# A change to a kernel

A Trainium2 kernel in raw Bass for eight cores. Each change is traced through the code before it is run; then its result is given, and at the end why.

## The inputs

From the reference program:

~~~python
kernel_name = 'mk_recurrent_d1_jaxref_2048_cbf732'
def setup_inputs(seed: int = 0):
    np.random.seed(seed)
    _w = jnp.asarray
    def _L0_attn_setup():
        import jax, jax.numpy as jnp
        import numpy as np
        D_MODEL = 2048
        NHEAD = 16
        LN_EPS = 1e-05
        key = jax.random.key(seed)
        ks = jax.random.split(key, 6)
        scale = 1.0 / np.sqrt(D_MODEL)
        return {'x': jax.random.normal(ks[0], (4, 4096, D_MODEL), dtype=jnp.float32), 'Wq': jax.random.normal(ks[1], (D_MODEL, D_MODEL), dtype=jnp.float32) * scale, 'Wv': jax.random.normal(ks[2], (D_MODEL, D_MODEL), dtype=jnp.float32) * scale, 'Wg': jax.random.normal(ks[3], (D_MODEL, D_MODEL), dtype=jnp.float32) * scale, 'Wo': jax.random.normal(ks[4], (D_MODEL, D_MODEL), dtype=jnp.float32) * scale, 'beta': jnp.full((NHEAD,), -0.2, dtype=jnp.float32), 'ln_g': jnp.ones((D_MODEL,), dtype=jnp.float32), 'ln_b': jnp.zeros((D_MODEL,), dtype=jnp.float32)}
    _L0_attn_in = _L0_attn_setup()
    def _L0_ffn_setup():
        import jax, jax.numpy as jnp
        import numpy as np
        DIM = 2048
        INNER = 4 * DIM
        EPS = 1e-05
        def simple_rms_norm(x):
            d = x.shape[-1]
            n = jnp.linalg.norm(x, axis=-1, keepdims=True)
            return x / jnp.maximum(n, 1e-12) * jnp.sqrt(jnp.asarray(d, x.dtype))
        def activation_quant(x):
            scale = 127.0 / jnp.clip(jnp.max(jnp.abs(x), axis=-1, keepdims=True), EPS)
            return jnp.clip(jnp.round(x * scale), -128, 127) / scale
        def weight_quant(w):
            scale = 1.0 / jnp.clip(jnp.mean(jnp.abs(w)), EPS)
            return jnp.clip(jnp.round(w * scale), -1, 1) / scale
        def ste(x, q):
            return x + jax.lax.stop_gradient(q - x)
        def bitlinear158(x, w):
            xn = simple_rms_norm(x)
            xq = ste(xn, activation_quant(xn))
            wq = ste(w, weight_quant(w))
            return jnp.einsum('bsi,oi->bso', xq, wq)
        key = jax.random.key(seed)
        k1, k2, k3 = jax.random.split(key, 3)
        x = jax.random.normal(k1, (4, 2048, DIM), dtype=jnp.float32)
        w1 = jax.random.normal(k2, (INNER, DIM), dtype=jnp.float32) * DIM ** (-0.5)
        w2 = jax.random.normal(k3, (DIM, INNER), dtype=jnp.float32) * INNER ** (-0.5)
        return {'x': x, 'w1': w1, 'w2': w2}
    _L0_ffn_in = _L0_ffn_setup()
    _d = {
        "L0_attn_x": _L0_attn_in["x"],
        "L0_attn_Wq": _L0_attn_in["Wq"],
        "L0_attn_Wv": _L0_attn_in["Wv"],
        "L0_attn_Wg": _L0_attn_in["Wg"],
        "L0_attn_Wo": _L0_attn_in["Wo"],
        "L0_attn_beta": _L0_attn_in["beta"],
        "L0_attn_ln_g": _L0_attn_in["ln_g"],
        "L0_attn_ln_b": _L0_attn_in["ln_b"],
        "L0_ffn_w1": _L0_ffn_in["w1"],
        "L0_ffn_w2": _L0_ffn_in["w2"],
    }
    _x0 = _d["L0_attn_x"]
    _d["L0_attn_x"] = jax.random.normal(jax.random.fold_in(jax.random.key(seed), 1), (2, 16384, 2048), dtype=_x0.dtype)
    del _x0
    return _d
~~~

## The kernel

This version passes the check below. Parts that the changes do not touch are left out, as marked.

~~~python
import numpy as np
import ml_dtypes
import concourse.bass as bass
import concourse.mybir as mybir
from concourse.bass_utils import run_bass_kernel_spmd
from contextlib import ExitStack
F32 = mybir.dt.float32
BF16 = mybir.dt.bfloat16
FP8 = mybir.dt.float8e4
I32 = mybir.dt.int32
AF = mybir.ActivationFunctionType
ALU = mybir.AluOpType
AX = mybir.AxisListType
D = 2048
INNER = 8192
NCORE = 8
TOK = 4096
PREF = 12288
NPT = PREF // 128
NT = 512
LN_EPS = 1e-5
SQD = 45.254833995939045
SQI = 90.50966799187809
Q, GV, GG, GO = 0, 1, 2, 3
# ... lines 25 to 33 left out
        self.sem, self.n, self.table = sem, 0, table
    def up(self, *name, k=1):
        self.n += k
        if name:
            self.table[name] = self.n
        return k
    def mark(self, *name):
        self.table[name] = self.n
    def at(self, *name):
        return self.table.get(name, 1)
# ... lines 44 to 47 left out
def abs_share(st, s):
# ... lines 49 to 55 stand in the diff
    return [k for k in range(12, 25) if slot_step(k) == s]
# ... lines 57 to 66 stand in the diff
    return share(QUANT_SHARE[st], s)
# ... lines 68 to 97 left out
    for qd, first in ((6, 8), (7, 24)):
# ... lines 99 to 113 left out
def _program(nc, tables):
    def dt(name, shape, dtyp, kind):
        return nc.dram_tensor(name, shape, dtyp, kind=kind).ap()
    x_d = dt("xr", [TOK, D], F32, "ExternalInput")
    xT_d = dt("xT", [8, 16, 128, NT], F32, "ExternalInput")
# ... lines 119 to 133 left out
    with ExitStack() as ctx:
        base = (nc.sbuf_base + 63) // 64 * 64
        spot = [0]
        def at(name, width, dtyp, off):
            return nc.alloc_sbuf_tensor_at(name, [128, width], dtyp, offset=base + off)
        OX, OY, ORING, OZ = 0, 65536, 131072, 147456
        OXT, OROW, OMACC, OBG, OQST, OP, OSM = 163840, 172032, 176128, 178176, 194560, 198656, 206848
        xn = at("xn", 32768, BF16, OX)
# ... lines 142 to 145 left out
        xs = [at(f"xs{i}", 2048, F32, OZ + 8192 * i if i < 2 else OY + 8192 * (i - 2)) for i in range(4)]
        xt = [at(f"xt{i}", 512, F32, OXT + 2048 * i) for i in range(4)]
# ... lines 148 to 159 stand in the diff
        St = [at(f"St{i}", 512, F32, OP + 2048 * i) for i in range(2)]
        sqt = [at(f"sqt{i}", 512, F32, OP + 4096 + 2048 * i) for i in range(2)]
        gate = [at(f"gate{i}", 512, BF16, OP + 1024 * i) for i in range(4)]
# ... lines 163 to 165 left out
        xq = [at(f"xq{i}", 8192, BF16, OX + 16384 * i) for i in range(2)]
# ... lines 167 to 189 left out
        def small(name, width, dtyp=F32):
            size = {F32: 4, BF16: 2}[dtyp]
            t = at(name, width, dtyp, OSM + spot[0])
            spot[0] += (width * size + 31) // 32 * 32
            return t
        ident = small("identsb", 128)
# ... lines 196 to 207 left out
        MEAN = small("MEAN", 32)
        VAR = small("VAR", 32)
        RS = small("RS", 32)
# ... lines 211 to 219 stand in the diff
        pln = [small(f"pln{i}", 4) for i in range(2)]
        pbias = [small(f"pbias{i}", 4) for i in range(2)]
        psx = [small(f"psx{i}", 4) for i in range(2)]
        ptm = small("ptm", 4)
        expc = [small(f"expc{i}", 64) for i in range(2)]
        BASE = [small(f"BASE{i}", 64, BF16) for i in range(2)]
# ... lines 226 to 230 left out
        ps = [ctx.enter_context(nc.psum_tensor(f"ps{i}", [128, 512], F32)) for i in range(8)]
        def tally(name):
            return Tally(ctx.enter_context(nc.semaphore(name)), tables.setdefault(name, {}))
        T = tally("t_done")
        V = tally("v_done")
        S = tally("s_done")
        CL = tally("consts_loaded")
        XS = [tally(f"x_loaded{i}") for i in range(4)]
        XT = [tally(f"xt_loaded{i}") for i in range(4)]
        XP = [tally(f"xq_loaded{i}") for i in range(4)]
        P = tally("p_done")
# ... lines 242 to 252 left out
        def xn_at(c, n):
            return xn[:, 2048 * c + 512 * n:2048 * c + 512 * n + 512]
# ... lines 255 to 281 left out
            return w2_d[(i - 64) // 2, :, 2048 * (i % 2) + 1024 * hh:2048 * (i % 2) + 1024 * hh + 1024]
# ... lines 283 to 320 stand in the diff
                    b.wait_ge(T.sem, T.at("pz", 22))
                elif g < 260:
# ... lines 323 to 329 left out
            def load_pair(j):
                if j >= 2:
# ... lines 332 to 347 stand in the diff
            for st in (GV, GG, GO):
                for s in range(64):
# ... lines 350 to 363 stand in the diff
                        load_pair(QUANT_BASE[st] + j)
# ... lines 365 to 401 left out
        def pool(b):
# ... lines 403 to 407 left out
            def load_pref(g):
                old = home_before(g)
# ... lines 410 to 425 stand in the diff
                if c == 0:
                    b.tensor_copy(tok(sumy, n), y_at(c, n)).then_inc(P.sem, P.up("sumy", hf, s))
                else:
                    b.wait_ge(P.sem, P.at("sumy", hf, s - 4))
                    b.tensor_tensor(tok(sumy, n), tok(sumy, n), y_at(c, n), ALU.add).then_inc(P.sem, P.up("sumy", hf, s))
            def add_square(hf, s):
# ... lines 432 to 435 left out
                b.tensor_tensor(tok(sumq, n), tok(sumq, n), sqt[s % 2][:, :], ALU.add).then_inc(P.sem, P.up("sumq", hf, s))
            b.wait_ge(XS[3].sem, XS[3].at("x", 3))
            load_pref(0)
            for c in range(4):
# ... lines 440 to 450 stand in the diff
                for k in slot_at(s):
                    if 13 <= k < 22:
                        load_pref(k + 2)
# ... lines 454 to 457 left out
            for k in range(16, 128):
# ... lines 459 to 461 left out
                if st == GV:
                    for s in range(4 * c, 4 * c + 4):
                        add_sum(hf, s)
# ... lines 465 to 474 stand in the diff
# ... lines 475 to 479 left out
                b.wait_ge(S.sem, S.at("xq", i - 4))
                b.dma_start(out=xt[i % 4][:, :], in_=xT_d[blk, c]).then_inc(XP[i % 4].sem, XP[i % 4].up("xt", i, k=16))
# ... lines 482 to 491 left out
                    b.wait_ge(T.sem, T.at("up", 0, 63))
# ... lines 493 to 575 left out
        def vector(b):
            def own():
                b.wait_ge(V.sem, V.n)
# ... lines 579 to 670 stand in the diff
# ... lines 671 to 699 left out
            def pref_part(k, q):
                if q == 0:
                    if k > 0:
                        pref_var(k - 1)
                    if k < 24:
                        pref_expc(k)
                elif q == 1:
                    if k > 0:
                        pref_bias(k - 1)
                    if k < 24:
                        pref_stats(k, 0)
                elif q == 3 and k < 24:
                    pref_stats(k, 1)
# ... lines 713 to 717 left out
            def q_chunk(blk, c):
                i = 128 + 16 * blk + c
                X = XT[i % 4] if blk < 2 else XP[i % 4]
                b.wait_ge(X.sem, X.at("xt", i))
                own()
# ... lines 723 to 748 stand in the diff
                    pref_part(k, q)
# ... lines 750 to 775 left out
            for hf in range(2):
                if hf == 1:
# ... lines 778 to 783 left out
                    b.tensor_scalar(wcol[:, 2:4], ps[4][:, 0:2], 1.0 / (INNER * D), 1e-5, ALU.mult, ALU.max
                                    ).then_inc(V.sem, V.up("wmean"))
                    own()
# ... lines 787 to 793 stand in the diff
# ... lines 794 to 798 left out
                    b.wait_ge(T.sem, T.at("mm", hf, GV, s))
                    b.wait_ge(S.sem, S.at("ev", hf, Q, 63))
# ... lines 801 to 826 left out
                    b.tensor_scalar(tok(sumq, n), tok(sumq, n), 0.0, None, ALU.max).then_inc(V.sem, V.up("yvar", hf, n))
                def gated(s):
                    c1, n1 = divmod(s, 4)
                    b.wait_ge(S.sem, S.at("ev", hf, GG, s))
# ... lines 831 to 833 left out
                for s, (c, n) in enumerate(steps(hf, GG)):
# ... lines 835 to 842 left out
                    b.scalar_tensor_tensor(nrmt[s % 2][:, :], nrmt[s % 2][:, :], lng[:, c:c + 1], tok(sumq, n),
                                           ALU.mult, ALU.mult).then_inc(V.sem, V.up("nrm2", hf, s))
                    if hf == 1:
                        quant_share(GG, s)
# ... lines 847 to 862 stand in the diff
# ... lines 863 to 870 left out
                b.wait_ge(T.sem, T.at("up", blk, ic))
# ... lines 872 to 883 left out
                    b.tensor_copy(hmax[p][:, :], hsq[i % 2][:, :]).then_inc(V.sem, V.up("acc", blk, ic))
                else:
                    b.tensor_tensor(hmax[p][:, :], hmax[p][:, :], hsq[i % 2][:, :], ALU.max
                                    ).then_inc(V.sem, V.up("acc", blk, ic))
                if blk > 0 and ic == 0:
                    b.tensor_copy(hsum[p][:, :], hsq[i % 2][:, :]).then_inc(V.sem, V.up("acc", blk, ic))
                elif blk > 0:
                    b.tensor_tensor(hsum[p][:, :], hsum[p][:, :], hsq[i % 2][:, :], ALU.add
                                    ).then_inc(V.sem, V.up("acc", blk, ic))
# ... lines 893 to 1073 left out
        def scalar(b):
            def own():
                b.wait_ge(S.sem, S.n)
            b.wait_ge(CL.sem, CL.at("all"))
            b.activation(lam[:, :], beta[:, :], AF.Sigmoid).then_inc(S.sem, S.up())
            own()
# ... lines 1080 to 1100 stand in the diff
                if q == 0 and g >= 2:
# ... lines 1102 to 1120 left out
            def pref_part(k, q):
                if q == 0 and k > 0:
                    pref_ln(k - 1)
                elif q == 1 and k > 0:
                    pref_base(k - 1)
                if k < 24:
                    pref_pass(k, q)
            def evac(hf, st, s, c, n, bank):
                b.wait_ge(T.sem, T.at("mm", hf, st, s))
# ... lines 1130 to 1135 stand in the diff
                        b.wait_ge(V.sem, V.at("yg", hf, s - 4))
                    elif s == 0:
                        b.wait_ge(V.sem, V.at("kept", hf, 15))
                    b.activation(gate[s % 4][:, :], ps[bank][:, :], AF.Silu).then_inc(S.sem, S.up("ev", hf, st, s))
                else:
                    if n == 0 and c >= 2:
                        b.wait_ge(SS[c % 2].sem, SS[c % 2].at("s", hf, c - 2))
                    elif n == 0:
                        b.wait_ge(V.sem, V.at("yg", hf, 63))
                    b.activation(sst[c % 2][:, 512 * n:512 * n + 512], ps[bank][:, :], AF.Copy
                                 ).then_inc(S.sem, S.up("ev", hf, st, s))
# ... lines 1147 to 1151 left out
            def quant_scale(st, s, n=64):
                for j in (quant_steps(st, s) if n == 64 else share(QUANT_SHARE[st], s, n)):
                    j += QUANT_BASE[st]
                    for g in (256 + 2 * j, 257 + 2 * j):
                        b.wait_ge(BG[g % 4].sem, BG[g % 4].at("bg", g))
                        if g == 256:
                            b.wait_ge(V.sem, V.at("wscale"))
# ... lines 1159 to 1177 stand in the diff
            pref_part(12, 2)
# ... lines 1179 to 1185 stand in the diff
                for k in slot_at(s):
# ... lines 1187 to 1197 left out
            def q_conv(blk, c):
                i = 128 + 16 * blk + c
                b.wait_ge(V.sem, V.at("xqi", i))
                if blk < 2 and c == 0:
                    b.wait_ge(T.sem, T.at("mm", 1, GG, 63))
                b.activation(xq[blk % 2][:, 512 * c:512 * c + 512], xti[i % 4][:, :], AF.Copy
                             ).then_inc(S.sem, S.up("xq", i))
            for hf in range(2):
# ... lines 1206 to 1212 stand in the diff
                for s, (c, n) in enumerate(steps(hf, GV)):
                    b.wait_ge(V.sem, V.at("y", hf, s))
                    if s >= 6:
                        b.wait_ge(P.sem, P.at("sumq", hf, s - 2))
# ... lines 1217 to 1226 left out
                for s, (c, n) in enumerate(steps(hf, GG)):
                    evac(hf, GG, s, c, n, s % 4)
                    if s == 3:
                        for k in range(4):
                            b.wait_ge(V.sem, V.at("yvar", hf, k))
                            b.activation(tok(sumq, k), tok(sumq, k), AF.Ln, bias=eps).then_inc(S.sem, S.up())
                            own()
                            b.activation(tok(sumq, k), tok(sumq, k), AF.Exp, scale=-0.5).then_inc(S.sem, S.up("yrs", hf, k))
                    if hf == 0:
                        absmean(GG, s)
# ... lines 1237 to 1252 stand in the diff
                            k = (s - 5) // 2
# ... lines 1254 to 1261 left out
                    b.wait_ge(V.sem, V.at("acc", (i - 2) // 64, (i - 2) % 64))
# ... lines 1263 to 1324 left out
        def tensor(b):
            b.wait_ge(CL.sem, CL.at("all"))
            b.wait_ge(V.sem, V.at("init"))
            def spread(bank, src, n):
                for m in range(4):
# ... lines 1330 to 1347 stand in the diff
                    i = 4 * g + jj
                    for k in range(4):
                        mm = b.matmul(ps[4 + k][0:16, :], BASE[g % 2][:, 16 * jj:16 * jj + 16],
                                      pref(i)[0][:, 512 * k:512 * k + 512], start=(i == 0), stop=(i == NPT - 1))
                    mm.then_inc(T.sem, T.up("pt", i))
                T.mark("pz", g)
            def project(hf, st, s, c, n, bank):
                r = ring_attn(hf, st, c)
                src = y_at if st == GO else xn_at
                b.wait_ge(RG[r % 4].sem, RG[r % 4].at("w", r))
                for dc in range(16):
                    mm = b.matmul(ps[bank][:, :], wr[r % 4][:, 128 * dc:128 * dc + 128], src(dc, n),
                                  start=(dc == 0), stop=(dc == 15))
                mm.then_inc(T.sem, T.up("mm", hf, st, s))
                if n == 3:
                    T.mark("blk", r)
            def q_rows(blk, banks):
                if blk == 1:
                    b.wait_ge(V.sem, V.at("qrow", 0, 2))
# ... lines 1367 to 1392 stand in the diff
                        pref_group(k - 2)
                if s == 47:
                    pref_group(23)
                b.wait_ge(S.sem, S.at("ev", 0, Q, s - 4 if s >= 20 else min(s - 2, 15)))
# ... lines 1397 to 1403 left out
            for hf in range(2):
                if hf == 1:
                    for s, (c, n) in enumerate(steps(1, Q)):
                        if s == 1:
# ... lines 1408 to 1416 stand in the diff
                    if s >= 4:
# ... lines 1418 to 1424 stand in the diff
                            b.wait_ge(V.sem, V.at("carry", c - 1))
                        for dc in range(16):
                            mm = b.matmul(ps[4][:, c:c + 1], wr[r % 4][:, 128 * dc:128 * dc + 128],
# ... lines 1428 to 1430 left out
                for s, (c, n) in enumerate(steps(hf, GG)):
                    if s >= 4:
                        b.wait_ge(S.sem, S.at("ev", hf, GG, s - 4))
# ... lines 1434 to 1441 left out
                    if s == 3:
                        for k in range(4):
                            b.wait_ge(P.sem, P.at("sumq", hf, 60 + k))
                            b.wait_ge(V.sem, V.at("ymean", hf, k))
                            b.matmul(ps[4 + k][:, :], ones[:, :], tok(sumq, k), start=True, stop=True
# ... lines 1447 to 1459 stand in the diff
# ... lines 1460 to 1468 left out
                    b.wait_ge(S.sem, S.at("ev", 1, GO, 60 + ic - EARLY))
# ... lines 1470 to 1484 left out
                    b.wait_ge(S.sem, S.at("xq", 128 + 16 * blk + 15))
# ... lines 1486 to 1488 left out
                mm.then_inc(T.sem, T.up("up", blk, ic))
# ... lines 1490 to 1543 left out
                b.wait_ge(V.sem, V.at("acc", blk, 63))
# ... lines 1545 to 1617 left out
        seq, t0 = k // 4, TOK * (k % 4)
        xc = np.ascontiguousarray(x[seq, t0:t0 + TOK])
# ... lines 1620 to 1634 left out
~~~

## The check

Each version is built for the chip and then run in the instruction-level simulator with its race detector on. The run must end, and the outputs must be finite and agree with the reference within bounds. A version can fail by a data race, a semaphore race, a deadlock, NaN or inf, wrong values, a read of memory that it has not written, or a refusal by the build. The simulator fills memory that was never written with NaN and refuses most reads of bytes that still belong to an earlier tile. The race detector takes semaphore waits and drains, with what follows from them, as order. Queue order serves between TensorE's matmuls and transposes, except in the row-tile case below; on another engine it does not order a compute instruction's write after an earlier compute instruction's read, whatever the distance. It also counts as data races, when nothing orders them, two engines on one PSUM bank and 32-partition quadrant, reads included; two matmuls from different row tiles of one tiling mode into one bank and quadrant; and two Pool instructions in which different Q7 cores both read or both write the same 16 partitions, the cores being counted from each operand's start partition. A wait on an engine's compute instruction covers its earlier compute instructions. Most reads of SBUF or PSUM bytes last written under another tensor's name are refused, padding included.

## Change 1, to the kernel above

~~~diff
--- before.py
+++ after.py
@@ -49,7 +49,7 @@
     if st == 0:
         return [ABS_BASE[0] + g for g in share(ABS_SHARE[0], s - 48, 16)] if s >= 48 else []
     return [ABS_BASE[st] + g for g in share(ABS_SHARE[st], s)]
-PREF_HOME = [0, 1, 2, 3, 0, 1, 2, 3, 0, 1, 2, 4, 0, 1, 2, 4, 0, 1, 4, 0, 1, 4, 0, 1]
+PREF_HOME = [0, 1, 2, 3, 0, 1, 2, 3, 0, 1, 2, 0, 4, 1, 2, 0, 4, 1, 0, 4, 1, 0, 4, 1]
 def slot_step(k):
     return 16 + (k - 12) * 30 // 12
 def slot_at(s):
@@ -57,10 +57,8 @@
 def home_before(g):
     old = [i for i in range(g) if PREF_HOME[i] == PREF_HOME[g]]
     return old[-1] if old else -1
-def o0_step(i):
-    return 5 + i * 58 // 63
-def o0_chunks(s):
-    return [divmod(i + 64, 16) for i in range(64) if o0_step(i) == s]
+def turn_step(j):
+    return 6 + j * 53 // 15
 def quant_steps(st, s):
     if st == Q:
         return share(QUANT_SHARE[Q], s, 56) if s < 56 else []
@@ -148,12 +146,13 @@
         xti = [at(f"xti{i}", 512, I32, OXT + 2048 * i) for i in range(4)]
         meanb = at("meanb", 512, F32, OROW)
         rsb = at("rsb", 512, F32, OROW + 2048)
-        macc = [at("macc0", 512, F32, OMACC), at("macc1", 512, F32, OP + 4096)]
+        xnt = [at(f"xnt{i}", 2048, BF16, OXT + 4096 * i) for i in range(2)]
+        fx = at("fx", 192, F32, OMACC)
+        MX = at("MX", 32, F32, OMACC + 1024)
         bg = [at(f"bg{i}", 1024, F32, OBG + 4096 * i) for i in range(4)]
         bgi = [at(f"bgi{i}", 1024, I32, OBG + 4096 * i) for i in range(4)]
         pf = [[at(f"pf{h}{j}", 2048, BF16, home + 4096 * j) for j in range(4)]
               for h, home in enumerate((OBG, OY + 49152, OY + 32768, OY + 16384, OZ))]
-        xsq = [at(f"xsq{i}", 512, F32, OQST + 2048 * i) for i in range(2)]
         qst = [at(f"qst{i}", 2048, FP8, OQST + 2048 * i) for i in range(2)]
         junk = at("junk", 2048, BF16, OP)
         zb = at("zb", 2048, BF16, OP + 4096)
@@ -211,9 +210,9 @@
         AQ = small("AQ", 32)
         E1 = small("E1", 32)
         bst = small("bst", 24)
-        mv = small("mv", 8)
+        MV = small("MV", 64)
+        identb = small("identb", 128, BF16)
         lnv = small("lnv", 4)
-        fx = small("fx", 24)
         pbst = small("pbst", 24)
         pmv = small("pmv", 4)
         pvar = [small(f"pvar{i}", 4) for i in range(2)]
@@ -283,38 +282,34 @@
         def quant_dst(j):
             dst = wq1_d if j < 64 else wq2_d
             return dst[(j % 64) // 2, :, 2048 * (j % 2):2048 * (j % 2) + 2048]
-        def macc_of(n):
-            return macc[n % 2 if n < 4 else 0]
         def xs_at(i):
             return i if i < 4 else i % 2
         def pref(i):
             h = PREF_HOME[i // 4]
             return pf[h][i % 4], PF[h][i % 4]
+        def xn_turned(i, q):
+            t0 = 512 * (i // 4 % 4) + 128 * (i % 4)
+            return xn[:, 8192 * q:8192 * q + 8192].rearrange("p (c t) -> p c t", c=4)[:, :, t0:t0 + 128]
+        def turn_bank(i, q):
+            return (2 if i < 16 else 6) + q % 2
         def wide(col):
             return col.broadcast_to([128, 128])
         def sync(b):
-            def load_x(n, m):
-                i = 4 * n + m
-                if n == 4 and m < 2:
+            def load_x(i):
+                if i in (16, 17):
                     b.wait_ge(V.sem, V.at("yg", 0, 63))
                 elif i >= 4:
-                    b.wait_ge(V.sem, V.at("xst", i - 4 if i < 6 else i - 2))
-                r = 512 * n + 128 * m
+                    b.wait_ge(V.sem, V.at("xmx", i - 4 if i < 6 else i - 2))
+                    b.wait_ge(S.sem, S.at("xnt", i - 4 if i < 6 else i - 2))
                 k = xs_at(i)
-                b.dma_start(out=xs[k][:, :], in_=x_d[r:r + 128, :]).then_inc(XS[k].sem, XS[k].up("x", i, k=16))
-            def load_xt(n, c):
-                i = 16 * n + c
-                if i >= 4:
-                    b.wait_ge(P.sem, P.at("xn", i - 4))
-                    b.wait_ge(S.sem, S.at("xsq", i - 4))
-                b.dma_start(out=xt[i % 4][:, :], in_=xT_d[n, c]).then_inc(XT[i % 4].sem, XT[i % 4].up("xt", i, k=16))
+                b.dma_start(out=xs[k][:, :], in_=x_d[128 * i:128 * i + 128, :]).then_inc(XS[k].sem, XS[k].up("x", i, k=16))
             def load_xq(blk, c):
                 i = 128 + 16 * blk + c
                 if i < 132:
-                    b.wait_ge(P.sem, P.at("xn", i - 4))
+                    b.wait_ge(T.sem, T.at("xtr", 31, 3))
                 else:
                     b.wait_ge(V.sem, V.at("xqi", i - 4))
-                b.wait_ge(S.sem, S.at("xq", i - 4) if i >= 132 else S.at("xsq", i - 4))
+                    b.wait_ge(S.sem, S.at("xq", i - 4))
                 b.dma_start(out=xt[i % 4][:, :], in_=xT_d[blk, c]).then_inc(XT[i % 4].sem, XT[i % 4].up("xt", i, k=16))
             def load_bg(g, k):
                 if g < 4:
@@ -332,16 +327,13 @@
                     store_quant(j - 2)
                 for hh in range(2):
                     load_bg(256 + 2 * j + hh, 2 * j + hh)
-            for m in range(4):
-                load_x(0, m)
+            for i in range(4):
+                load_x(i)
             for dst, src in ((ident, ident_i), (iota, iota_i), (beta, beta_i), (lng, lng_i), (lnb, lnb_i)):
                 b.dma_start(out=dst[:, :], in_=src).then_inc(CL.sem, CL.up(k=16))
             b.dma_start(out=id16[0:16, :], in_=id16_i).then_inc(CL.sem, CL.up("all", k=16))
-            for n in range(4):
-                for c in range(16):
-                    load_xt(n, c)
-                    if n < 3 and c in (1, 2, 5, 8):
-                        load_x(n + 1, (1, 2, 5, 8).index(c))
+            for i in range(4, 16):
+                load_x(i)
             for s in range(48, 64):
                 for g in abs_share(0, s):
                     load_bg(g, g)
@@ -350,14 +342,12 @@
                     for g in abs_share(st, s):
                         load_bg(g, g)
                     if st == GO:
-                        if s < 4:
-                            load_x(4, s)
-                            load_xt(4, s)
-                        for n, c in o0_chunks(s):
-                            if (n, c) < (7, 12):
-                                load_xt(n + (c + 4) // 16, (c + 4) % 16)
-                            if n < 7 and c in (1, 2, 5, 8):
-                                load_x(n + 1, (1, 2, 5, 8).index(c))
+                        if s == 6:
+                            load_x(16)
+                            load_x(17)
+                        for j in range(14):
+                            if turn_step(j) + 8 == s:
+                                load_x(18 + j)
             for st in range(4):
                 for s in range(64):
                     for j in quant_steps(st, s):
@@ -410,16 +400,11 @@
                 if old >= 0:
                     b.wait_ge(T.sem, T.at("pz", old))
                 elif PREF_HOME[g] == 4:
-                    b.wait_ge(V.sem, V.at("xst", 15))
+                    b.wait_ge(V.sem, V.at("xmx", 15))
+                    b.wait_ge(S.sem, S.at("xnt", 15))
                 for i in range(4 * g, 4 * g + 4):
                     t, sem = pref(i)
                     b.dma_start(out=t[:, :], in_=xp_d[128 * i:128 * i + 128, :]).then_inc(sem.sem, sem.up("p", i, k=16))
-            def x_norm(n, c):
-                i = 16 * n + c
-                b.wait_ge(V.sem, V.at("xc", i))
-                if n >= 4 and c == 0:
-                    b.wait_ge(T.sem, T.at("mm", 0, GG, 60 + n - 4))
-                b.tensor_tensor(xn_at(c, n % 4), xt[i % 4][:, :], rsb[:, :], ALU.mult).then_inc(P.sem, P.up("xn", i))
             def add_sum(hf, s):
                 c, n = divmod(s, 4)
                 b.wait_ge(V.sem, V.at("y", hf, s))
@@ -440,11 +425,8 @@
                 load_w(0, Q, c)
             for g in range(1, 4):
                 load_pref(g)
-            for n in range(4):
-                for c in range(16):
-                    x_norm(n, c)
-                    if c in (4, 9, 14) and n + c > 4:
-                        load_pref(3 * n + c // 5 + 3)
+            for g in range(4, 15):
+                load_pref(g)
             for c in range(4, 8):
                 load_w(0, Q, c)
             for s in range(16, 64):
@@ -465,10 +447,6 @@
                         if c > 0:
                             add_square(hf, s)
                 if st == GO:
-                    if hf == 0:
-                        for s in range(4 * c, 4 * c + 4):
-                            for xnn, xc in o0_chunks(s):
-                                x_norm(xnn, xc)
                     b.wait_ge(S.sem, S.at("ev", hf, GO, 4 * c + 3))
                     b.dma_start(out=s_d[hf, c], in_=sst[c % 2][:, :]
                                 ).then_inc(SS[c % 2].sem, SS[c % 2].up("s", hf, c, k=16))
@@ -579,92 +557,62 @@
             b.memset(ones[:, :], 1.0).then_inc(V.sem, V.up())
             b.memset(cons[:, 0:1], LN_EPS).then_inc(V.sem, V.up())
             b.memset(cons[:, 1:2], 0.0).then_inc(V.sem, V.up("init"))
-            def x_sub(n, m):
-                i = 4 * n + m
-                h = xs_at(i)
-                b.wait_ge(XS[h].sem, XS[h].at("x", i))
-                own()
-                for k in range(4):
-                    b.bn_stats(bst[:, 6 * k:6 * k + 6], xs[h][:, 512 * k:512 * k + 512]
-                               ).then_inc(V.sem, V.up("xst", i))
-                own()
-                b.bn_aggr(mv[:, 2 * m:2 * m + 2], bst[:, :]).then_inc(V.sem, V.up())
-                if m == 3:
-                    own()
-                    b.tensor_copy(MEAN[:, 4 * n:4 * n + 4], mv[:, 0:8:2]).then_inc(V.sem, V.up())
-                    own()
-                    b.tensor_copy(VAR[:, 4 * n:4 * n + 4], mv[:, 1:8:2]).then_inc(V.sem, V.up("xvar", n))
-            def x_rows(n, banks):
-                b.wait_ge(T.sem, T.at("bmean", n))
-                own()
-                b.tensor_copy(meanb[:, :], ps[banks[0]][:, :]).then_inc(V.sem, V.up("meanb", n))
-                b.wait_ge(T.sem, T.at("brs", n))
-                if n > 0:
-                    b.wait_ge(P.sem, P.at("xn", 16 * n - 1))
-                own()
-                b.tensor_copy(rsb[:, :], ps[banks[1]][:, :]).then_inc(V.sem, V.up("rsb", n))
-            def x_max(n, c):
-                i = 16 * n + c
-                b.wait_ge(S.sem, S.at("xsq", i))
-                own()
-                acc = macc_of(n)
-                if c == 0 and n > 4:
-                    b.wait_ge(T.sem, T.at("mtr", n - 1))
-                if c == 0:
-                    b.tensor_copy(acc[:, :], xsq[i % 2][:, :]).then_inc(V.sem, V.up("xmax", i))
-                else:
-                    b.tensor_tensor(acc[:, :], acc[:, :], xsq[i % 2][:, :], ALU.max).then_inc(V.sem, V.up("xmax", i))
-            def x_chunk(n, c):
-                i = 16 * n + c
-                t = xt[i % 4]
-                b.wait_ge(XT[i % 4].sem, XT[i % 4].at("xt", i))
-                own()
-                b.tensor_tensor(t[:, :], t[:, :], meanb[:, :], ALU.subtract).then_inc(V.sem, V.up("xc", i))
-                if c > 0:
-                    x_max(n, c - 1)
-                if c == 15:
-                    x_max(n, c)
-            def refine(f):
-                own()
-                b.reciprocal(f[:, 16:24], f[:, 8:16]).then_inc(V.sem, V.up())
-                own()
-                b.scalar_tensor_tensor(f[:, 16:24], f[:, 0:8], 0.5, f[:, 16:24], ALU.mult, ALU.mult).then_inc(V.sem, V.up())
-                own()
-                b.scalar_tensor_tensor(f[:, 8:16], f[:, 8:16], 0.5, f[:, 16:24], ALU.mult, ALU.add).then_inc(V.sem, V.up())
-            def x_final(n, bank):
-                cc = slice(4 * n, 4 * n + 4)
-                b.wait_ge(T.sem, T.at("mtr", n))
-                own()
-                b.reduce_max(fx[:, 0:4], ps[bank][:, :].rearrange("p (m f) -> p m f", m=4), AX.X
-                             ).then_inc(V.sem, V.up("xmx", n))
-                b.tensor_tensor(fx[:, 4:8], RS[:, cc], RS[:, cc], ALU.mult).then_inc(V.sem, V.up())
-                own()
-                b.scalar_tensor_tensor(fx[:, 4:8], VAR[:, cc], float(D), fx[:, 4:8], ALU.mult, ALU.mult
+            def x_tile(i):
+                k = xs_at(i)
+                b.wait_ge(XS[k].sem, XS[k].at("x", i))
+                own()
+                for q in range(4):
+                    b.bn_stats(bst[:, 6 * q:6 * q + 6], xs[k][:, 512 * q:512 * q + 512]).then_inc(V.sem, V.up())
+                own()
+                b.bn_aggr(MV[:, 2 * i:2 * i + 2], bst[:, :]).then_inc(V.sem, V.up("xvar", i))
+                own()
+                b.tensor_scalar(xs[k][:, :], xs[k][:, :], MV[:, 2 * i:2 * i + 1], None, ALU.subtract
+                                ).then_inc(V.sem, V.up("xc", i))
+                own()
+                b.reduce_max(MX[:, i:i + 1], xs[k][:, :], AX.X, apply_absolute_value=True).then_inc(V.sem, V.up("xmx", i))
+            def refine(f, k=8):
+                own()
+                b.reciprocal(f[:, 2 * k:3 * k], f[:, k:2 * k]).then_inc(V.sem, V.up())
+                own()
+                b.scalar_tensor_tensor(f[:, 2 * k:3 * k], f[:, 0:k], 0.5, f[:, 2 * k:3 * k], ALU.mult, ALU.mult
                                        ).then_inc(V.sem, V.up())
                 own()
-                b.tensor_scalar(fx[:, 0:8], fx[:, 0:8], 1e-34, None, ALU.max).then_inc(V.sem, V.up("xn2", n))
-                b.wait_ge(S.sem, S.at("xnrm", n))
-                refine(fx)
-                own()
-                b.tensor_scalar(fx[:, 12:16], fx[:, 12:16], 1e-12, None, ALU.max).then_inc(V.sem, V.up())
-                own()
-                b.reciprocal(fx[:, 16:20], fx[:, 12:16]).then_inc(V.sem, V.up())
-                own()
-                b.tensor_scalar(fx[:, 16:20], fx[:, 16:20], SQD, None, ALU.mult).then_inc(V.sem, V.up())
-                own()
-                b.tensor_tensor(fx[:, 20:24], fx[:, 8:12], RS[:, cc], ALU.mult).then_inc(V.sem, V.up())
-                own()
-                b.tensor_tensor(fx[:, 20:24], fx[:, 20:24], fx[:, 16:20], ALU.mult).then_inc(V.sem, V.up())
-                own()
-                b.tensor_scalar(fx[:, 20:24], fx[:, 20:24], 1e-5, None, ALU.max).then_inc(V.sem, V.up())
-                own()
-                b.reciprocal(fx[:, 0:4], fx[:, 20:24]).then_inc(V.sem, V.up())
-                b.tensor_scalar(E1[:, cc], fx[:, 20:24], 1.0 / 127.0, None, ALU.mult).then_inc(V.sem, V.up())
-                own()
-                b.scalar_tensor_tensor(fx[:, 0:4], fx[:, 16:20], 127.0, fx[:, 0:4], ALU.mult, ALU.mult
+                b.scalar_tensor_tensor(f[:, k:2 * k], f[:, k:2 * k], 0.5, f[:, 2 * k:3 * k], ALU.mult, ALU.add
                                        ).then_inc(V.sem, V.up())
-                own()
-                b.tensor_tensor(AQ[:, cc], fx[:, 0:4], RS[:, cc], ALU.mult).then_inc(V.sem, V.up("xfin", n))
+            def x_final():
+                own()
+                b.tensor_copy(MEAN[:, :], MV[:, 0:64:2]).then_inc(V.sem, V.up())
+                b.tensor_copy(VAR[:, :], MV[:, 1:64:2]).then_inc(V.sem, V.up())
+                b.tensor_tensor(fx[:, 0:32], MX[:, :], MX[:, :], ALU.mult).then_inc(V.sem, V.up())
+                b.wait_ge(S.sem, S.at("xrs", 31))
+                b.tensor_tensor(fx[:, 32:64], RS[:, :], RS[:, :], ALU.mult).then_inc(V.sem, V.up())
+                own()
+                b.scalar_tensor_tensor(fx[:, 32:64], VAR[:, :], float(D), fx[:, 32:64], ALU.mult, ALU.mult
+                                       ).then_inc(V.sem, V.up())
+                own()
+                b.tensor_scalar(fx[:, 0:64], fx[:, 0:64], 1e-34, None, ALU.max).then_inc(V.sem, V.up("xn2"))
+                b.wait_ge(S.sem, S.at("xnrm"))
+                refine(fx, 64)
+                own()
+                b.tensor_scalar(fx[:, 96:128], fx[:, 96:128], 1e-12, None, ALU.max).then_inc(V.sem, V.up())
+                own()
+                b.reciprocal(fx[:, 128:160], fx[:, 96:128]).then_inc(V.sem, V.up())
+                own()
+                b.tensor_scalar(fx[:, 128:160], fx[:, 128:160], SQD, None, ALU.mult).then_inc(V.sem, V.up())
+                own()
+                b.tensor_tensor(fx[:, 160:192], fx[:, 64:96], RS[:, :], ALU.mult).then_inc(V.sem, V.up())
+                own()
+                b.tensor_tensor(fx[:, 160:192], fx[:, 160:192], fx[:, 128:160], ALU.mult).then_inc(V.sem, V.up())
+                own()
+                b.tensor_scalar(fx[:, 160:192], fx[:, 160:192], 1e-5, None, ALU.max).then_inc(V.sem, V.up())
+                own()
+                b.reciprocal(fx[:, 0:32], fx[:, 160:192]).then_inc(V.sem, V.up())
+                b.tensor_scalar(E1[:, :], fx[:, 160:192], 1.0 / 127.0, None, ALU.mult).then_inc(V.sem, V.up())
+                own()
+                b.scalar_tensor_tensor(fx[:, 0:32], fx[:, 128:160], 127.0, fx[:, 0:32], ALU.mult, ALU.mult
+                                       ).then_inc(V.sem, V.up())
+                own()
+                b.tensor_tensor(AQ[:, :], fx[:, 0:32], RS[:, :], ALU.mult).then_inc(V.sem, V.up("xfin"))
             def pref_expc(g):
                 p = g % 2
                 if g >= 2:
@@ -723,26 +671,21 @@
                 b.tensor_tensor(xt[i % 4][:, :], xt[i % 4][:, :], meanb[:, :], ALU.subtract).then_inc(V.sem, V.up())
                 own()
                 b.tensor_tensor(xti[i % 4][:, :], xt[i % 4][:, :], rsb[:, :], ALU.mult).then_inc(V.sem, V.up("xqi", i))
-            for m in range(4):
-                x_sub(0, m)
+            x_tile(0)
             b.wait_ge(CL.sem, CL.at("all"))
             b.wait_ge(S.sem, S.at("lnl"))
             b.tensor_scalar(lnl[:, :], lnl[:, :], -1e4, None, ALU.max).then_inc(V.sem, V.up())
             own()
             b.tensor_scalar(expb[:, :], lnl[:, :], iota[:, 0:1], None, ALU.mult).then_inc(V.sem, V.up())
-            for n in range(4):
-                x_rows(n, (2, 3))
-                for c in range(16):
-                    x_chunk(n, c)
-                    if n < 3 and c in (1, 4, 7, 10):
-                        x_sub(n + 1, (1, 4, 7, 10).index(c))
-                    if c < 15:
-                        pref_part(3 * n + c // 5, c % 5)
-                    if n > 0 and c == 8:
-                        x_final(n - 1, 2)
+            b.tensor_copy(identb[:, :], ident[:, :]).then_inc(V.sem, V.up("identb"))
+            for i in range(16):
+                n, m = divmod(i, 4)
+                if i > 0:
+                    x_tile(i)
+                for p in range(4 * m, min(4 * m + 4, 15)):
+                    pref_part(3 * n + p // 5, p % 5)
             pref_part(12, 0)
             pref_part(12, 1)
-            x_final(3, 2)
             pref_part(12, 3)
             for k in range(13, 25):
                 for q in (0, 1, 3):
@@ -787,7 +730,7 @@
                     b.reciprocal(wcol[:, 4:6], wcol[:, 2:4]).then_inc(V.sem, V.up("wscale"))
                     for s in range(64):
                         if s == 0:
-                            x_final(7, 5)
+                            x_final()
                             own()
                             b.tensor_scalar(E1[:, :], E1[:, :], wcol[:, 2:3], None, ALU.mult).then_inc(V.sem, V.up("e1"))
                         quant_share(Q, s)
@@ -847,16 +790,8 @@
                 gated(63)
                 for s in range(64):
                     if hf == 0:
-                        if s < 4:
-                            x_sub(4, s)
-                        for n, c in o0_chunks(s):
-                            if c == 0:
-                                x_rows(n, (6, 7))
-                            x_chunk(n, c)
-                            if n > 4 and c == 3:
-                                x_final(n - 1, 5)
-                            if n < 7 and c in (1, 4, 7, 10):
-                                x_sub(n + 1, (1, 4, 7, 10).index(c))
+                        if s % 4 == 0:
+                            x_tile(16 + s // 4)
                     else:
                         if s in (3, 36):
                             q_rows(s // 32, (5, 6, 7))
@@ -1080,21 +1015,28 @@
             b.activation(lnl[:, :], lam[:, :], AF.Ln).then_inc(S.sem, S.up("lnl"))
             b.wait_ge(V.sem, V.at("init"))
             eps = cons[:, 0:1]
-            def x_rs(n):
-                b.wait_ge(V.sem, V.at("xvar", n))
-                own()
-                b.activation(lnv[:, :], VAR[:, 4 * n:4 * n + 4], AF.Ln, bias=eps).then_inc(S.sem, S.up())
-                own()
-                b.activation(RS[:, 4 * n:4 * n + 4], lnv[:, :], AF.Exp, scale=-0.5).then_inc(S.sem, S.up("xrs", n))
-            def x_nrm(n):
-                b.wait_ge(V.sem, V.at("xn2", n))
-                b.activation(fx[:, 8:16], fx[:, 0:8], AF.Sqrt).then_inc(S.sem, S.up("xnrm", n))
-            def x_sq(n, c):
-                i = 16 * n + c
+            def x_rs(i):
+                b.wait_ge(V.sem, V.at("xvar", i))
+                own()
+                b.activation(lnv[:, 0:1], MV[:, 2 * i + 1:2 * i + 2], AF.Ln, bias=eps).then_inc(S.sem, S.up())
+                own()
+                b.activation(RS[:, i:i + 1], lnv[:, 0:1], AF.Exp, scale=-0.5).then_inc(S.sem, S.up("xrs", i))
+            def x_nt(i):
                 b.wait_ge(V.sem, V.at("xc", i))
                 if i >= 2:
-                    b.wait_ge(V.sem, V.at("xmax", i - 2))
-                b.activation(xsq[i % 2][:, :], xt[i % 4][:, :], AF.Square).then_inc(S.sem, S.up("xsq", i))
+                    b.wait_ge(T.sem, T.at("xtr", i - 2, 3))
+                b.wait_ge(S.sem, S.at("xrs", i))
+                b.activation(xnt[i % 2][:, :], xs[xs_at(i)][:, :], AF.Copy, scale=RS[:, i:i + 1]
+                             ).then_inc(S.sem, S.up("xnt", i))
+            def x_ev(i, q):
+                b.wait_ge(T.sem, T.at("xtr", i, q))
+                if i == 16 and q == 0:
+                    b.wait_ge(T.sem, T.at("mm", 0, GG, 63))
+                b.activation(xn_turned(i, q), ps[turn_bank(i, q)][:, :].rearrange("p (c t) -> p c t", c=4), AF.Copy
+                             ).then_inc(S.sem, S.up("xev", i, q))
+            def x_nrm():
+                b.wait_ge(V.sem, V.at("xn2"))
+                b.activation(fx[:, 64:128], fx[:, 0:64], AF.Sqrt).then_inc(S.sem, S.up("xnrm"))
             def pref_pass(g, q):
                 jj = q // 2
                 t, sem = pref(4 * g + 2 + jj)
@@ -1130,6 +1072,8 @@
                 if st == Q:
                     if hf == 1 and s == 0:
                         b.wait_ge(T.sem, T.at("mm", 0, GO, 63))
+                    elif s == 0:
+                        b.wait_ge(V.sem, V.at("xmx", 3))
                     b.activation(y_at(c, n), ps[bank][:, :], AF.Copy).then_inc(S.sem, S.up("ev", hf, st, s))
                 elif st == GG:
                     if s >= 4:
@@ -1159,19 +1103,23 @@
                         b.activation(bgi[g % 4][:, :], bg[g % 4][:, :], AF.Copy,
                                      scale=wcol[:, 4:5] if j < 64 else wcol[:, 5:6]).then_inc(S.sem, S.up("qs", g))
             order = q0_steps()
-            x_rs(0)
-            for n in range(4):
-                for c in range(16):
-                    x_sq(n, c)
-                    if c < 15 and c % 5 < 4:
-                        pref_part(3 * n + c // 5, c % 5)
-                    if n > 0 and c in (2, 4, 6, 8):
-                        s = 4 * (n - 1) + (2, 4, 6, 8).index(c)
-                        evac(0, Q, s, order[s][0], order[s][1], s % 2)
-                    if n > 0 and c == 8:
-                        x_nrm(n - 1)
-                    if n < 3 and c == 11:
-                        x_rs(n + 1)
+            for i in range(16):
+                n, m = divmod(i, 4)
+                x_rs(i)
+                for p in range(4 * m, 4 * m + 4):
+                    if p < 15 and p % 5 < 4:
+                        pref_part(3 * n + p // 5, p % 5)
+                    if p % 4 == 0:
+                        x_nt(i)
+                    elif p % 4 == 1:
+                        x_ev(i, 0)
+                        x_ev(i, 1)
+                        if n > 0:
+                            s = i - 4
+                            evac(0, Q, s, order[s][0], order[s][1], s % 2)
+                    elif p % 4 == 2:
+                        x_ev(i, 2)
+                        x_ev(i, 3)
             pref_part(12, 0)
             pref_part(12, 1)
             evac(0, Q, 12, order[12][0], order[12][1], 0)
@@ -1179,7 +1127,6 @@
             evac(0, Q, 13, order[13][0], order[13][1], 1)
             pref_part(12, 3)
             evac(0, Q, 14, order[14][0], order[14][1], 0)
-            x_nrm(3)
             evac(0, Q, 15, order[15][0], order[15][1], 1)
             part = 4
             for s in range(16, 64):
@@ -1206,7 +1153,7 @@
                 if hf == 1:
                     for s, (c, n) in enumerate(steps(1, Q)):
                         if s == 2:
-                            x_nrm(7)
+                            x_nrm()
                         evac(1, Q, s, c, n, s % 4)
                         if s >= 2:
                             quant_scale(Q, s - 2)
@@ -1237,16 +1184,20 @@
                     else:
                         quant_scale(GG, s)
                 for s, (c, n) in enumerate(steps(hf, GO)):
+                    if hf == 0:
+                        for j in range(16):
+                            if turn_step(j) == s:
+                                x_rs(16 + j)
+                            if turn_step(j) + 1 == s:
+                                x_nt(16 + j)
+                            if turn_step(j) + 3 == s:
+                                x_ev(16 + j, 0)
+                                x_ev(16 + j, 1)
+                            if turn_step(j) + 4 == s:
+                                x_ev(16 + j, 2)
+                                x_ev(16 + j, 3)
                     evac(hf, GO, s, c, n, s % 4)
                     if hf == 0:
-                        if s == 4:
-                            x_rs(4)
-                        for xnn, xc in o0_chunks(s):
-                            x_sq(xnn, xc)
-                            if xnn > 4 and xc == 3:
-                                x_nrm(xnn - 1)
-                            if xnn < 7 and xc == 11:
-                                x_rs(xnn + 1)
                         absmean(GO, s)
                     else:
                         if s % 2 == 1 and s > 3:
@@ -1330,18 +1281,20 @@
                     mm = b.matmul(ps[bank][:, 128 * m:128 * m + 128], wide(src[:, 4 * n + m:4 * n + m + 1]), ident[:, :],
                                   start=True, stop=True)
                 return mm
-            def x_rows(n, banks):
-                b.wait_ge(S.sem, S.at("xrs", n))
-                if n > 0:
-                    b.wait_ge(V.sem, V.at("rsb", n - 1))
-                spread(banks[0], MEAN, n).then_inc(T.sem, T.up("bmean", n))
-                spread(banks[1], RS, n).then_inc(T.sem, T.up("brs", n))
-            def x_maxes(n, bank):
-                b.wait_ge(V.sem, V.at("xmax", 16 * n + 15))
-                for m in range(4):
-                    mm = b.matmul(ps[bank][:, 128 * m:128 * m + 128], macc_of(n)[:, 128 * m:128 * m + 128], ident[:, :],
-                                  start=True, stop=True)
-                mm.then_inc(T.sem, T.up("mtr", n))
+            def x_turn(i, q):
+                if q == 0:
+                    b.wait_ge(S.sem, S.at("xnt", i))
+                if q >= 2:
+                    b.wait_ge(S.sem, S.at("xev", i, q - 2))
+                elif i == 16:
+                    b.wait_ge(V.sem, V.at("yvar", 0, 3))
+                elif i > 0:
+                    b.wait_ge(S.sem, S.at("xev", i - 1, q + 2))
+                for j in range(4):
+                    c = 4 * q + j
+                    mm = b.matmul(ps[turn_bank(i, q)][:, 128 * j:128 * j + 128], xnt[i % 2][:, 128 * c:128 * c + 128],
+                                  identb[:, :], start=True, stop=True)
+                mm.then_inc(T.sem, T.up("xtr", i, q))
             def pref_group(g):
                 b.wait_ge(S.sem, S.at("base", g))
                 for jj in range(4):
@@ -1367,26 +1320,25 @@
                 for src, bank, k in ((MEAN, banks[0], 0), (AQ, banks[1], 1), (E1, banks[2], 2)):
                     spread(bank, src, blk).then_inc(T.sem, T.up("qrow", blk, k))
             order = q0_steps()
-            x_rows(0, (2, 3))
-            for n in range(4):
-                for g in range(max(3 * n - 1, 0), 3 * n + 2):
-                    pref_group(g)
-                if n < 3:
-                    if n > 0:
-                        b.wait_ge(V.sem, V.at("xmx", n - 1))
-                    x_rows(n + 1, (2, 3))
-                for s in range(4 * n, 4 * n + 4):
-                    if s >= 2:
-                        b.wait_ge(S.sem, S.at("ev", 0, Q, s - 2))
-                    b.wait_ge(P.sem, P.at("xn", 16 * n + 15))
-                    project(0, Q, s, order[s][0], order[s][1], s % 2)
-                    if s == 4 * n + 1:
-                        if n < 3:
-                            b.wait_ge(V.sem, V.at("meanb", n + 1))
-                        else:
-                            b.wait_ge(V.sem, V.at("xmx", 2))
-                        x_maxes(n, 2)
-            b.wait_ge(V.sem, V.at("xmx", 3))
+            def first(s):
+                n = s // 4
+                if s >= 2:
+                    b.wait_ge(S.sem, S.at("ev", 0, Q, s - 2))
+                b.wait_ge(S.sem, S.at("xev", 4 * n + 3, 3))
+                project(0, Q, s, order[s][0], order[s][1], s % 2)
+            b.wait_ge(V.sem, V.at("identb"))
+            for i in range(16):
+                n, m = divmod(i, 4)
+                x_turn(i, 0)
+                x_turn(i, 1)
+                if n > 0:
+                    first(i - 4)
+                x_turn(i, 2)
+                x_turn(i, 3)
+                if m < 3 and 3 * n - 1 + m >= 0:
+                    pref_group(3 * n - 1 + m)
+            for s in range(12, 16):
+                first(s)
             for s in range(16, 64):
                 for k in slot_at(s):
                     if k > 12:
@@ -1408,9 +1360,8 @@
                             b.wait_ge(V.sem, V.at("wtot"))
                             b.matmul(ps[4][:, 0:2], ones[:, :], wcol[:, 0:2], start=True, stop=True
                                      ).then_inc(T.sem, T.up("wtot"))
-                            x_maxes(7, 5)
                         b.wait_ge(S.sem, S.at("ev", 1, Q, s - 4) if s >= 4 else S.at("ev", 0, GO, 60 + s))
-                        b.wait_ge(P.sem, P.at("xn", 16 * (4 + n) + 15))
+                        b.wait_ge(S.sem, S.at("xev", 16 + 4 * n + 3, 3))
                         project(1, Q, s, c, n, s % 4)
                 for s, (c, n) in enumerate(steps(hf, GV)):
                     r = ring_attn(hf, GV, c)
@@ -1418,7 +1369,6 @@
                         b.wait_ge(V.sem, V.at("scan", hf, s - 4))
                     else:
                         b.wait_ge(S.sem, S.at("ev", hf, Q, 63))
-                        b.wait_ge(V.sem, V.at("xmx", 3 if hf == 0 else 7))
                     if hf == 0 and n == 0:
                         b.wait_ge(RG[r % 4].sem, RG[r % 4].at("w", r))
                         if c > 0:
@@ -1447,13 +1397,13 @@
                                      ).then_inc(T.sem, T.up("ymsq", hf, k))
                 for s, (c, n) in enumerate(steps(hf, GO)):
                     if hf == 0:
-                        if s == 5:
-                            x_rows(4, (6, 7))
-                        for xnn, xc in o0_chunks(s):
-                            if xnn > 4 and xc == 0:
-                                x_maxes(xnn - 1, 5)
-                            if xnn < 7 and xc == 15:
-                                x_rows(xnn + 1, (6, 7))
+                        for j in range(16):
+                            if turn_step(j) + 3 == s:
+                                x_turn(16 + j, 0)
+                                x_turn(16 + j, 1)
+                            if turn_step(j) + 4 == s:
+                                x_turn(16 + j, 2)
+                                x_turn(16 + j, 3)
                     elif s in (2, 34):
                         q_rows(s // 32, (5, 6, 7))
                     b.wait_ge(S.sem, S.at("ev", hf, GO, s - 4) if s >= 4 else S.at("ev", hf, GG, 60 + s))
~~~

### Trace

1. Hunks in order.
- `PREF_HOME` permuted: home 4 (OZ) now serves groups 12, 16, 19, 22.
- `turn_step` replaces `o0_step`.
- `xnt` (2 x 4096 B) lies over `xt` at OXT. `fx` (768 B) and `MX` (OMACC+1024) lie over the old `macc0`. `xsq` and `macc1` go.
- `MV` and `identb` join the small area; `mv` and the small `fx` go.
- Sync: `load_x(i)` waits on "xmx" and "xnt"; `load_xt` goes; `load_xq` waits on "xtr".
- Pool: `x_norm` goes; groups 4..14 load in a row.
- Vector: `x_tile` and a single `x_final`.
- Scalar: `x_nt`, `x_ev`, one `x_nrm`.
- Tensor: `x_turn` in banks 2/3, then 6/7; `first(s)`; the "xmx" wait before GV goes.

2. Values. `x_turn` multiplies `xnt[:, 128c:128c+128]` (tokens on partitions) by `identb`, so the output is feature by token. For i=0, q=0 it fills bank 2 columns 0..511 with chunks c=0..3. `xn_turned` views `xn[:, 8192q:8192q+8192]` as c=4, t=2048 and takes t0=0. For i=15, q=3 it takes c=12..15 and t0=1536+384=1920. For i=31, `i//4%4` is 3, again 1920. This matches `xn_at(c, n)` = 2048c+512n. The bf16 value is rounded once in `x_nt`, and multiplying by one preserves it.

3. `x_final`: `fx[0:32]` is max squared and `fx[32:64]` is VAR*D*RS². Sqrt goes to 64:128. `refine(fx, 64)` uses 128:192 as scratch, exactly width 192. Then 96:128 is the norm, 128:160 its scaled reciprocal and 160:192 the maximum term. The old formula is kept column for column. `refine` with its default k=8 still uses 8:16 and 16:24.

4. Is every x buffer safe to reload? `xs_at` gives slots 0,1,2,3,0,1,0,1. Loads 4 and 5 wait for tiles 0 and 1; load 6 waits for tile 4; load 15 for 13. Both readers, `reduce_max` ("xmx") and `x_nt` ("xnt"), are waited for. Loads 16 and 17 wait for "yg" 63. That Vector point follows the GG matmuls, which follow every `xev` of the first half and all prefix groups, including home 4's last, 22.

5. `xs[2]` and `xs[3]` lie at OY, where `evac(0, Q, 0)` writes y. Vector's use is closed by `V.at("xmx", 3)`. Scalar's own read in `x_nt(3)` would not be ordered by its queue, but `evac` waits for "mm" 0, and `first(0)` waited for `xev` (3,3), which covers "xnt" 3. That chain orders the write.

6. `xnt` and the banks. `x_nt(i)` waits for `xtr(i-2, 3)` before rewriting slot i%2. Bank 2 is written at q=0 after `xev(i-1, 2)` and at q=2 after `xev(i, 0)`; bank 3 likewise with q=1 and q=3. At i=16 the banks are 6/7, last used by the `ymsq` matmuls and read by Vector; `V.at("yvar", 0, 3)` covers those reads. `xev(15, 3)` is older. GO projections use s%4, so no meeting there. `project` at s=16 and later can use banks 2/3 only after an "ev" count that follows `xev(15,3)`.

7. Does the first loop deadlock? Tensor at i=4: turn 0, turn 1, `first(0)`, turns 2 and 3, `pref_group(2)`. Scalar at i=4: part (3,0), `x_nt(4)`, part (3,1) giving base 2, `x_ev` 0 and 1, `evac` 0, then `x_ev` 2 and 3. The orders agree. Group 0 runs at i=1, and base 0 comes at p=6 of i=1. At i=14, p=11 gives base 10, and `pref_group(10)` follows turn 3. Vector has no wait on the turns, only on its loads and the prefix parts.

8. Prefix loads. Group 4 waits pz 0 (i=1) and is read at i=5. Group 8 waits pz 4 (i=6). Group 11 is now home 0, waits pz 8 (i=12), and its first stats are at p=11 of i=14. Group 12 waits "xmx" 15 and "xnt" 15, neither of which needs group 12, whose stats come after the loop. Groups 13 and 14 wait pz 9 and 10, both inside the loop. Later: 15 after 11, 16 after 12, 18 after 15, 21 after 18, 22 after 19, 23 after 20. Group 18, loaded at k=16, needs pz 15 from k=17 and is read at k=18, so it is available in time. Last of home 0 is 21, and the background loads wait pz 22. Home 1 ends at 23, home 2 at 14 and home 3 at 7, as before, so the y regions are free in time.

9. GO of the first half. `turn_step` runs 6, 9, 13, ... 55, 59; the last turns and evacuations fall at 62 and 63. Scalar `x_rs(30)` at s=55 needs load 30, which sync issues at s=56 (48+8). Can that cycle through `load_bg`? Scalar stuck at 55 has finished absmean of 54; sync must pass the loads of 55 and 56 with four buffers free. It holds with up to two per step. There are 256 mean blocks spread over three full stages and part of Q; the shares are in omitted lines. Load 31 is issued at 59, while `x_rs(31)` is also at 59, which is easier. `x_tile(31)` at Vector s=60 is not tied to other engines' step numbers.

10. `xn` overwrite: `x_ev(16,0)` waits for "mm" GG 63, the last reader of the old half. In the second half the Q projection waits `xev(16+4n+3, 3)`: 19, 23, 27, 31. `load_xq` for i<132 waits `xtr(31,3)`, closing the `xnt` reads beneath `xt`; that also follows the Scalar writes. The XT counts now start with these loads, and `at` uses the table.

11. The removed `V.at("xmx", 7)` before GV also covered Vector's read of `ps[4]` for "wmean". GV of the second half waits "scan" s-4 and "ev" Q 63, which fits four banks shared with Q (0..3); the carry into `ps[4]` is under `hf == 0`. Later ymean waits for the y sums, which Pool makes from y that Vector writes after that read. No conflict in the printed lines.

12. `MX` columns 0..15 must live from Q until `x_final`, where `macc0` was dead between. Any tensor placed at OMACC meanwhile would be in omitted lines; none is printed. `fx` is first written by Vector after MX is full. `RS` is read after "xrs" 31. Each `own()` separates dependent pairs. `lnv` is rewritten only after Scalar's `own()`.

13. Operands: Copy with a pointer scale already serves `quant_scale`; bf16 operands and fp32 PSUM are legal for the matmul. `reduce_max` with `apply_absolute_value` is a builder argument. The small area grows by 256+256-32-96 = 384 B; its total cannot be formed from the printed lines.

14. Weighing: the riskiest new access is `x_ev` writing `xn` over live tokens while banks 6/7 change hands; the waits on "mm" GG 63 and "yvar" 3 close it. The home permutation and step schedule also close. Residual risk lies in omitted aliases at OMACC, leftover names that default to 1, and the small area. A pass is the forecast.

Verdict before the run: it passes the check (chance of passing: 77 in 100).

### Result

The version passed the check. It also gave the right result on a Trainium2 chip.

## Why change 1 passed

A near version deadlocked:

~~~text
DeadlockException: Deadlock detected!
simulate(): machine quiescent with 5 timeline(s) still parked — deadlock:
  Core 0: PL waits for DVE, DVE waits for PL.
  Core 0: PL is stuck at I-3146 (EventSemaphore, just before kernel.py:407): v_done (Sem101) is 324 and must be >= 336. DVE I-6847 (BNStats, kernel.py:630) would add 1, but comes 2 instructions after I-6845, where DVE is stuck; 5844 more instructions would add to it.
  Core 0: DVE is stuck at I-6845 (EventSemaphore, just before kernel.py:630): pref_loaded40 (Sem133) is 0 and must be >= 16. PL I-3148 (DMACopy, kernel.py:407) would add 16, but comes 2 instructions after I-3146, where PL is stuck; 3 more instructions would add to it.
[cut]
~~~

From that version to this one:

~~~diff
--- before.py
+++ after.py
@@ -50,5 +50,5 @@
         return [ABS_BASE[0] + g for g in share(ABS_SHARE[0], s - 48, 16)] if s >= 48 else []
     return [ABS_BASE[st] + g for g in share(ABS_SHARE[st], s)]
-PREF_HOME = [0, 1, 2, 3, 0, 1, 2, 3, 0, 1, 2, 4, 0, 1, 2, 4, 0, 1, 4, 0, 1, 4, 0, 1]
+PREF_HOME = [0, 1, 2, 3, 0, 1, 2, 3, 0, 1, 2, 0, 4, 1, 2, 0, 4, 1, 0, 4, 1, 0, 4, 1]
 def slot_step(k):
     return 16 + (k - 12) * 30 // 12
~~~

The place most easily broken is the first prefix load into home 4. `load_pref` makes it wait for `V.at("xmx", 15)` and `S.at("xnt", 15)`, because that home shares OZ with the x tiles.

Vector issues prefix parts inside its own tile loop. At i=14, p=11 it runs `pref_part(11, 1)`, hence `pref_stats(11, 0)`, before `x_tile(15)` produces "xmx" 15. Group 11 must therefore not depend on tile 15. The new `PREF_HOME` gives it home 0, whose previous user is group 8. It waits for "pz" 8, which Tensor signals at i=12. Home 4 starts with group 12, whose statistics come from `pref_part(12, 1)`, after the loop.

In the near version entry 11 was 4. The message shows exactly that cycle: PL waits for `v_done` 336 at 324, and DVE waits for `pref_loaded40`, at 0, which must reach 16. PL's blocked DMACopy would supply that 16. The name fits home 4, buffer 0, which holds tile 44. The deciding rule comes from the code: each engine's stream issues in program order, so a wait cannot be met by its own later instruction. The message confirms it. The pass includes a correct run on the chip.

The trace in hindsight. The forecast was right. Step 8 decided it: group 11 on home 0 waits "pz" 8 from i=12 and is first read by Vector at p=11 of i=14, while group 12 waits for tile 15 and is read after the loop. Step 14 ranked `x_ev` as the riskiest access; the near version's run shows the home order was a real one. Step 9 leaned on left-out shares for the `load_bg` cycle. Steps 12 and 13 left aliases at OMACC and the small-area total open. The pass settles these doubts for this version.

To carry over. When a buffer is reused for prefetches and its first load waits for the last tile of a loop, check that the same loop does not consume that load before it produces that tile; run the reader's loop by hand to the trip concerned.
